# A change to a kernel

A Trainium2 kernel in raw Bass. Each change is traced through the code before it is run; then its result is given, and at the end why.

## The inputs

The reference program's inputs, by name, type and shape:

~~~text
L0_attn_x: float32 [8, 512, 128]
L0_attn_wq: float32 [128, 128]
L0_attn_bq: float32 [128]
L0_attn_wk: float32 [128, 128]
L0_attn_bk: float32 [128]
L0_attn_wv: float32 [128, 128]
L0_attn_bv: float32 [128]
L0_attn_wp: float32 [128, 128]
L0_attn_bp: float32 [128]
L0_ffn_weight: float32 [128, 128]
L0_ffn_bias: float32 [128]
~~~

## The kernel

This version passes the check below. Parts that the changes do not touch are left out, as marked.

~~~python
from contextlib import ExitStack
import numpy as np
import concourse.bass as bass
from concourse import mybir
F32 = mybir.dt.float32
F32R = mybir.dt.float32r
BF16 = mybir.dt.bfloat16
U32 = mybir.dt.uint32
ALU = mybir.AluOpType
ACT = mybir.ActivationFunctionType
X = mybir.AxisListType.X
P = 128
# ... lines 13 to 15 left out
LN_EPS = 1e-5
N_HEAD = 16
MAGIC = 1.5 * 2.0 ** 20
# ... lines 19 to 25 stand in the diff
    NP = H // 2
    NG = H // 4
    SLOTS = 10
    NB = C // BLOCK
    VW = 32
    assert C == P and D == 8 and NT == 4 and NG == 4 and B % 2 == 0
    q_dram = nc.dram_tensor("q_parts", (3, D, 2 * NP, T), F32).ap()
    k_dram = nc.dram_tensor("k_parts", (2, D, 2 * NP, T), F32).ap()
    with ExitStack() as ctx:
        def sb(name, shape, dt=F32):
            return ctx.enter_context(nc.sbuf_tensor(name, shape, dt))
        def ps(name, shape):
            return ctx.enter_context(nc.psum_tensor(name, shape, F32))
        def sem(name):
            return ctx.enter_context(nc.semaphore(name))
        tab = sb("tab", [P, 2 * T + 2 * P])
        cos, sin = tab[:, 0:T], tab[:, T:2 * T]
        ident = tab[:, 2 * T:2 * T + P]
# ... lines 44 to 51 stand in the diff
        half4 = sb("half4", [P, NT])
# ... lines 53 to 60 stand in the diff
        qs = [sb(f"qs{i}", [P, NP, T], F32R) for i in range(2)]
        ks = [sb(f"ks{i}", [P, NP, 2, T], F32R) for i in range(2)]
        val = [sb(f"val{i}", [P, NT, H, VW]) for i in range(2)]
        negmax = sb("negmax", [P, 2, 2, 2, NT])
        maxrow = sb("maxrow", [16, 2, P], F32R)
        prob = [sb(f"prob{i}", [P, SLOTS, T]) for i in range(2)]
# ... lines 67 to 85 left out
        x2 = sb("x2", [P, NT, P])
        max_ps = [ps(f"max_ps{i}", [P, T]) for i in range(3)]
        exp_ps = [ps(f"exp_ps{i}", [P, T]) for i in range(2)]
        val_ps = ps("val_ps", [P, T])
# ... lines 90 to 96 stand in the diff
        parts_out = [sem("q_parts_out"), sem("k_parts_out")]
        q_stacked = sem("q_stacked")
        k_stacked = sem("k_stacked")
        maxrow_in = sem("maxrow_in")
        stored = sem("stored")
        cleared_stacks = sem("cleared_stacks")
        ones_set = sem("ones_set")
        constants_set = sem("constants_set")
        masks_cast = sem("masks_cast")
# ... lines 106 to 111 stand in the diff
        max_full = sem("max_full")
        max_done = sem("max_done")
        exp_full = sem("exp_full")
# ... lines 115 to 142 left out
        nmr2_done = sem("nmr2_done")
        x2_done = sem("x2_done")
        block = ctx.enter_context(nc.Block())
# ... lines 146 to 172 stand in the diff
            return not is_at(b, B - 2, B - 1)
        def misc_order(b):
            first, last = is_at(b, 0), is_at(b, B - 1)
            order = []
            for (g, k), what in MISC:
                if what in FRONT and not has_front(b) or last and (what == "v" or what == "max" and g == NG - 1):
                    continue
                if what == "linear" and is_at(b, 1):
                    continue
                if first and (what in BACK or what == "y" and g == 0):
                    if what == "y_back":
                        order.append(((g, k), "weights"))
                    continue
                order.append(((g, k), what))
            return order
# ... lines 188 to 196 stand in the diff
            def emptied(self, eng):
                eng.wait_ge(self.free, self.before + 1)
# ... lines 199 to 226 stand in the diff
                sp.dma_start(qs[par][64 * s + 32:64 * s + 33, 2 * g:2 * g + 2, :].bitcast(F32),
                             maxrow[8 * s:8 * s + 8, g % 2, :].bitcast(F32)).then_inc(maxrow_in, 16)
        def load_residual(sp, b):
            if not (is_at(b, 0)):
                sp.wait_ge(mv1_done, b)
# ... lines 232 to 251 stand in the diff
                    part = r if which == 0 else 0
                    src = dram[part:part + 2, :, NP * s:NP * s + NP, :].rearrange("r d p t -> (r d) p t")
                    if which == 0:
                        sp.dma_start(qs[par][rows, :, :].bitcast(F32), src).then_inc(q_stacked, 16)
                    else:
                        sp.dma_start(ks[par][rows, :, s, :].bitcast(F32), src).then_inc(k_stacked, 16)
                if which == 0:
                    m = 64 * s + 32
                    sp.dma_start(qs[par][m:m + 1, :, :].bitcast(F32),
                                 ks[par][m + 8:m + 9, :, s, :].bitcast(F32)).then_inc(q_stacked, 16)
        def stack_ones(sp, par):
            sp.wait_ge(ones_set, 1)
# ... lines 264 to 306 stand in the diff
                body(i, 0)
                body(i + 1, 1)
            body(B - 2, 0)
            body(B - 1, 1)
# ... lines 311 to 317 stand in the diff
                use.take(pe)
# ... lines 319 to 331 stand in the diff
                    last = nc.tensor.matmul(use.ps[:, i * P:(i + 1) * P], source[:, i * P:(i + 1) * P],
                                            weights, start=True, stop=True)
                last.then_inc(use.full, 1)
# ... lines 335 to 340 stand in the diff
                if not (isinstance(n, int) and n < ago):
                    pe.wait_ge(max_done, n - ago + 1)
                if u < 4:
                    parts = [(u, 3, 0)]
                    diagonal, mask = bank[:, 3 * P:T], causal_bf[:, 0, :]
# ... lines 346 to 360 left out
            def softmax_bank(b, g, k, par):
                n = NG * SLOTS * b + SLOTS * g + k
                if k == 0:
                    pe.wait_ge(maxrow_in, 32 * (NG * b + g + 1))
# ... lines 365 to 372 left out
                for c, j, at in parts:
                    p, s = head(g, c)
                    last = nc.tensor.matmul(exp_ps[k % 2][:, at:at + T - j * P],
                                            ks[par][:, p, s, j * P:(j + 1) * P],
                                            qs[par][:, p, j * P:T], start=True, stop=True)
                last.then_inc(exp_full, 1)
            def value_part(b, g, j, par):
# ... lines 380 to 383 left out
                for c in range(4):
# ... lines 385 to 392 left out
                    last = nc.tensor.matmul(val_ps[32 * c:32 * c + VW, j * P:T],
                                            val[par][:, j, 4 * g + c, :], pr, start=j == 0, stop=j == 2,
                                            skip_group_check=True)
                if j == 2:
                    last.then_inc(val_full, 1)
            def turn_max(b, g, use):
                pe.wait_ge(max_done, SLOTS * (NG * b + g + 1))
                use.take(pe)
                nc.tensor.transpose(use.ps[0:16, 0:P], negmax[:, g % 2, :, :, :].rearrange("p s q i -> p (s q i)"),
                                    ident).then_inc(use.full, 1)
            def turn_y(b, g, use):
                pe.wait_ge(y_copied, NG * b + g + 1)
# ... lines 405 to 414 left out
            def linear(use, turned):
                turned.emptied(pe)
                token_rows(use, backT, fwT[:, :])
            def turn_weights(use):
                pe.wait_ge(fw_step, 12)
# ... lines 420 to 439 stand in the diff
                first = is_at(b, 0)
                order = dict(misc_order(b))
                for g in range(NG):
                    for k in range(SLOTS):
                        softmax_bank(b, g, k, par)
# ... lines 445 to 448 left out
                        if k in (0, 2, 4, 6) and not (first and g == 0):
# ... lines 450 to 452 left out
                            else:
                                value_part(b, g - 1, j, par)
                        what = order.get((g, k))
                        if what == "max":
                            turn_max(*((b, g + 1) if g < NG - 1 else (b + 1, 0)), misc_use(b, what, g))
# ... lines 458 to 469 stand in the diff
                            turn_y_back(misc_use(b, "y_back"), misc_use(b, "y", 0))
                        if what == "project":
                            project_out(misc_use(b, "project"), misc_use(b, "y_back"))
                        if what == "xd":
                            turn_xd(b - 1, misc_use(b, "xd"))
# ... lines 475 to 488 left out
            project_out(TAIL["project"], TAIL["y_back"])
            turn_xd(B - 1, TAIL["xd"])
            linear(TAIL["linear"], TAIL["xd"])
        @block.scalar
        def _(act):
# ... lines 494 to 503 stand in the diff
                use.filled(act)
                if not (is_at(b, 0) and g == 0):
                    act.wait_ge(maxrow_in, 32 * n)
                nc.scalar.activation(maxrow[:, g % 2, :], use.ps[0:16, 0:P], ACT.Copy).then_inc(use.free, 1)
            def exponentials(b, g, k):
                n = NG * SLOTS * b + SLOTS * g + k
                act.wait_ge(exp_full, n + 1)
                if k == 0 and not (is_at(b, 0) and g < 2):
                    act.wait_ge(val_full, NG * b + g - 1)
                nc.scalar.activation(prob[g % 2][:, k, :], exp_ps[k % 2][:, :], ACT.Exp,
                                     scale=EXP_SCALE).then_inc(exp_done, 1)
            def copy_y(b, g):
                n = NG * b + g
                act.wait_ge(val_full, n + 1)
                nc.scalar.activation(y_raw[:, g % 2, :], val_ps[:, :], ACT.Copy).then_inc(y_copied, 1)
            def norm(b, which, h, i, ready, done):
                if i == 0:
                    act.wait_ge(ready, b + 1)
                one = nc.scalar.activation(h[:, i, :], h[:, i, :], ACT.Identity,
                                           bias=nmr[:, which, i:i + 1], scale=rstd[:, which, i:i + 1])
                if i == NT - 1:
                    one.then_inc(done, 1)
            act.dma_start(tab[:, 2 * T:], tables[:, 2 * T:]).then_inc(first_in, 16)
# ... lines 527 to 541 stand in the diff
                    for k in range(SLOTS):
                        exponentials(b, g, k)
                        if order.get((g, k)) == "max":
                            if g < NG - 1:
                                max_rows(b, g + 1, misc_use(b, "max", g))
                            else:
                                max_rows(b + 1, 0, misc_use(b, "max", g))
# ... lines 549 to 556 stand in the diff
                                split_hi(b + 2, 1)
                        if is_at(b, 0):
                            if (g, k) == ACT_AT["y_back"]:
                                copy_misc(misc_use(b, "y_back"), fwT[:, :], P)
# ... lines 561 to 582 left out
            copy_misc(TAIL["xd"], backT[:, :])
            for i in range(NT):
                norm(B - 1, 1, x2, i, nmr2_done, x2_done)
        @block.vector
# ... lines 587 to 604 stand in the diff
                V.tensor_tensor(val[par][:, :, :, 0:D],
                                use.ps[:, :].rearrange("p (i h d) -> p i h d", i=NT, d=D), bias,
                                ALU.add).then_inc(use.free, 1)
            def row_maxima(b, g, u):
                dve.wait_ge(max_full, SLOTS * NG * b + SLOTS * g + u + 1)
                bank, _ = max_bank(g, u)
# ... lines 611 to 613 left out
                if u < 4:
                    p, h = u // 2, u % 2
                    reduce(nm[:, h, p, 3:4], bank[:, :]).then_inc(max_done, 1)
                elif u < 8:
                    p, h = (u - 4) // 2, u % 2
                    reduce(nm[:, h, p, 2:3], bank[:, 0:3 * P])
                    reduce(nm[:, h, p, 0:1], bank[:, 3 * P:T]).then_inc(max_done, 1)
# ... lines 621 to 623 left out
            def norm_y(b, g, use):
                use.filled(dve)
                src = use.ps[:, :].rearrange("p (i c w) -> p i c w", i=NT, w=VW)
                V.reciprocal(rden[:, :, :], src[:, :, :, D]).then_inc(rden_set, 1)
                dve.wait_ge(rden_set, NG * b + g + 1)
                r = rden[:, :, :].rearrange("p i (c a) -> p i c a", a=1).broadcast_to([P, NT, 4, D])
                V.tensor_tensor(y_tok[:, :, 4 * g:4 * g + 4, :], src[:, :, :, 0:D], r, ALU.mult)\
                    .then_inc(use.free, 1)
# ... lines 632 to 639 stand in the diff
                use.emptied(dve)
                for i in range(NT):
                    last = V.bn_stats(stats[:, which, i, :], h[:, i, :])
                last.then_inc(st_done, 1)
            def moments(b, which, st_done, mv_done):
                ready = b + 1
# ... lines 646 to 652 stand in the diff
                last.then_inc(mv_done, 1)
            def shift(b, which, rstd_done, done):
                dve.wait_ge(rstd_done, b + 1)
                V.scalar_tensor_tensor(nmr[:, which, :], mv[:, which, :, 0], -1.0, rstd[:, which, :],
                                       ALU.mult, ALU.mult).then_inc(done, 1)
            def block_scales(b):
# ... lines 659 to 665 left out
                V.reciprocal(mxi[:, :], mxs[:, :]).then_inc(mxi_done, 1)
            def binades(b):
# ... lines 668 to 670 left out
            def magic(b):
# ... lines 672 to 675 left out
            def lower(b):
# ... lines 677 to 679 left out
            def quantize_weights():
# ... lines 681 to 694 left out
                step(8, V.scalar_tensor_tensor(r, m, -MAGIC, r, ALU.mult, ALU.add))
                step(9, V.scalar_tensor_tensor(o, m, MAGIC_ODD, a, ALU.mult, ALU.add))
                step(10, V.scalar_tensor_tensor(o, m, -MAGIC_ODD, o, ALU.mult, ALU.add))
                step(11, V.tensor_tensor(o, o, r, ALU.min))
                step(12, V.tensor_tensor(o, o, spread(scl), ALU.mult))
# ... lines 700 to 711 stand in the diff
            for u in range(SLOTS):
                row_maxima(0, 1, u)
            def body(b, par):
                first, last = is_at(b, 0), is_at(b, B - 1)
                order = dict(misc_order(b))
                for g in range(NG):
                    for k in range(SLOTS):
                        if g < 2:
                            row_maxima(b, g + 2, k)
                        elif not last:
                            row_maxima(b + 1, g - 2, k)
# ... lines 723 to 731 stand in the diff
                            add_residual(b - 1, misc_use(b, "project"), x1, x_res, xb_done)
                        if what == "linear":
                            add_residual(b - 2, misc_use(b, "linear"), x2, x1_bias, x1b_done)
                        if not first:
                            if (g, k) == DVE_AT["stats1"]:
# ... lines 737 to 776 left out
            add_residual(B - 1, TAIL["linear"], x2, x1_bias, x1b_done)
            row_stats(B - 1, TAIL["linear"], 1, x2, st2_done)
            moments(B - 1, 1, st2_done, mv2_done)
            shift(B - 1, 1, rstd2_done, nmr2_done)
        @block.gpsimd
# ... lines 782 to 796 stand in the diff
                if not isinstance(n, int):
                    gp.reg_mov(ready_reg, ready)
                    ready = gp.snap(ready_reg)
                gp.wait_ge(masks_cast, 3)
                gp.wait_ge(exp_done, ready)
                pr = prob[g % 2]
                if m < 2:
                    at, pattern = pr[:, 2 * m:2 * m + 2, 0:P], [[0, 2], [1, P]]
                elif m < 4:
                    at, pattern = pr[:, 2 * m:2 * m + 2, 0:2 * P], [[0, 2], [0, 2], [1, P]]
                else:
                    at = pr[:, 8:10, :].rearrange("p j (w c) -> p (j w) c", c=2 * P)[:, :, 0:P]
# ... lines 809 to 811 left out
            def bias_residual(b):
                gp.wait_ge(res_loaded, 16 * (b + 1))
                if not (is_at(b, 0)):
                    gp.wait_ge(mv1_done, b)
                bias = brow[:, 1, :].rearrange("p (a c) -> p a c", a=1).broadcast_to([P, NT, P])
                G.tensor_tensor(x_res[:, :, :], x_res[:, :, :], bias, ALU.add).then_inc(xb_done, 1)
            def deviation(b, which, ready, mid, done):
                gp.wait_ge(ready, b + 1)
                G.tensor_tensor(vpe[:, which, :], mv[:, which, :, 1], eps4[:, :], ALU.add).then_inc(mid, 1)
                gp.wait_ge(mid, b + 1)
                G.tensor_tensor(rstd[:, which, :], vpe[:, which, :], half4[:, :], ALU.pow).then_inc(done, 1)
            def over_scales(b):
                gp.wait_ge(mxi_done, b + 1)
                inv = mxi[:, :].rearrange("p (n a) -> p n a", a=1).broadcast_to([P, NT * NB, BLOCK])
                G.tensor_tensor(xq[:, :, :], x1[:, :, :].rearrange("p i (n c) -> p (i n) c", c=BLOCK), inv,
                                ALU.mult).then_inc(xq_done, 1)
            def bias_x1(b):
                gp.wait_ge(x1_done, b + 1)
                if not (is_at(b, 0)):
                    gp.wait_ge(mv2_done, b)
                bias = brow[:, 2, :].rearrange("p (a c) -> p a c", a=1).broadcast_to([P, NT, P])
                G.tensor_tensor(x1_bias[:, :, :], x1[:, :, :], bias, ALU.add).then_inc(x1b_done, 1)
            def round_add(b, odd):
                gp.wait_ge(mag_done, b + 1)
                G.tensor_tensor(rnd[:, odd, :, :], xq[:, :, :], mag[:, odd, :, :], ALU.add).then_inc(add_done, 1)
            def round_sub(b, odd):
                gp.wait_ge(add_done, 2 * b + 1 + odd)
                G.tensor_tensor(rnd[:, odd, :, :], rnd[:, odd, :, :], mag[:, odd, :, :], ALU.subtract)\
                    .then_inc(rnd_done if odd else even_done, 1)
            def dequantize(b):
                gp.wait_ge(min_done, b + 1)
                s = mxs[:, :].rearrange("p (n a) -> p n a", a=1).broadcast_to([P, NT * NB, BLOCK])
                G.tensor_tensor(rnd[:, 1, :, :], rnd[:, 0, :, :], s, ALU.mult).then_inc(xd_done, 1)
            G.memset(qs[0][:, :, :].bitcast(F32), 0.0).then_inc(cleared_stacks, 1)
# ... lines 846 to 852 stand in the diff
            gp.wait_ge(first_in, 16 * N_FIRST)
# ... lines 854 to 867 stand in the diff
            def body(b, par):
                for g in range(NG):
                    for k in range(SLOTS):
                        if k % 2 == 1:
# ... lines 872 to 884 stand in the diff
                            if (g, k) == POOL_AT["deviation1"]:
                                deviation(b - 1, 0, mv1_done, vpe1_done, rstd1_done)
                            if (g, k) == POOL_AT["over_scales"]:
                                over_scales(b - 1)
                            if (g, k) == POOL_AT["add_even"]:
# ... lines 890 to 920 left out
def constants(T, C):
    D = C // N_HEAD
    half = D // 2
    i = np.arange(half, dtype=np.float32)
# ... lines 925 to 933 stand in the diff
def kernel(L0_attn_x, L0_attn_wq, L0_attn_bq, L0_attn_wk, L0_attn_bk, L0_attn_wv, L0_attn_bv, L0_attn_wp,
           L0_attn_bp, L0_ffn_weight, L0_ffn_bias):
    import concourse.bacc as bacc
    from concourse.bass_utils import run_bass_kernel_spmd
# ... lines 938 to 954 stand in the diff
           for n, a in arrays.items()]
    out = nc.dram_tensor("y", (B, T, C), F32, kind="ExternalOutput").ap()
    build_layer(nc, *aps, out)
    r = run_bass_kernel_spmd(nc, [arrays], core_ids=[0])
    return r.results[0]["y"]
~~~

## The check

Each version is built for the chip and then run in the instruction-level simulator with its race detector on. The run must end, and the outputs must be finite and agree with the reference within bounds. A version can fail by a data race, a semaphore race, a deadlock, NaN or inf, wrong values, a read of memory that it has not written, or a refusal by the build. The simulator fills memory that was never written with NaN and refuses most reads of bytes that still belong to an earlier tile.

## Change 1, to the kernel above

~~~diff
--- before.py
+++ after.py
@@ -19,7 +19,7 @@
 MAGIC_ODD = MAGIC + 0.125
 EXPONENT_BITS = 0x7F800000
 NEG = -3.0e38
-def build_layer(nc, x, proj_wT, ffn_w, bias_cols, bias_rows, tables, out):
+def build_layer(nc, x, xT_in, proj_wT, ffn_w, bias_cols, bias_rows, tables, out):
     B, T, C = x.shape
     H, D = N_HEAD, C // N_HEAD
     NT = T // P
@@ -44,8 +44,8 @@
         causal = tab[:, 2 * T + P:2 * T + 2 * P]
         ident_bf = sb("ident_bf", [P, P], BF16)
         causal_bf = sb("causal_bf", [P, 2, P], BF16)
-        wT = sb("wT", [P, 6, P])
-        WQ, WQS, WK, WKS, WV, WO = range(6)
+        wT = sb("wT", [P, 4, P])
+        WQ, WK, WV, WO = range(4)
         bcol = sb("bcol", [P, 4])
         brow = sb("brow", [P, 3, P])
         eps4 = sb("eps4", [P, NT])
@@ -53,8 +53,7 @@
         fw = sb("fw", [P, NB, BLOCK])
         fw_s = sb("fw_s", [P, 4, NB])
         fwT = sb("fwT", [P, P])
-        x_in = sb("x_in", [P, NT, P])
-        xT = sb("xT", [P, T])
+        xT = [sb(f"xT{i}", [P, T]) for i in range(2)]
         rot_a = sb("rot_a", [P, 2, T])
         rot_b = sb("rot_b", [P, 2, T])
         part_hi = sb("part_hi", [P, 2, T], F32R)
@@ -90,7 +89,7 @@
         misc_ps = [ps(f"misc{i}", [P, T]) for i in range(2)]
         first_in = sem("first_in")
         const_in = sem("const_in")
-        ones_in = sem("ones_in")
+        ones_in = [sem(f"ones_in{i}") for i in range(2)]
         fw_in = sem("fw_in")
         x_loaded = sem("x_loaded")
         res_loaded = sem("res_loaded")
@@ -106,6 +105,8 @@
         fw_step = sem("fw_step")
         misc_full = [sem(f"misc_full{i}") for i in range(2)]
         misc_free = [sem(f"misc_free{i}") for i in range(2)]
+        swapped = sem("swapped")
+        sine_done = sem("sine_done")
         rotated = sem("rotated")
         hi_done = sem("hi_done")
         lo_done = sem("lo_done")
@@ -146,27 +147,27 @@
         x_tiles = x.rearrange("b (i p) c -> b p i c", p=P)
         out_tiles = out.rearrange("b (i p) c -> b p i c", p=P)
         EXP_SCALE = float(np.float32(1.0 / np.sqrt(D)))
-        N_FIRST, N_CONST = 3, 3
+        N_FIRST, N_CONST = 4, 3
         PARTS_OUT = (16 * 3, 16 * 2)
         Q_STACKED, K_STACKED = 16 * 6, 16 * 4
-        MISC = [((0, 1), "linear"), ((0, 3), "max"), ((0, 7), "v"), ((0, 9), "y"),
-                ((1, 1), "y_back"), ((1, 3), "max"), ((1, 5), "project"), ((1, 7), "xT"), ((1, 9), "y"),
-                ((2, 1), "q"), ((2, 3), "max"), ((2, 5), "q_swap"), ((2, 7), "k"), ((2, 9), "y"),
-                ((3, 1), "k_swap"), ((3, 3), "max"), ((3, 8), "xd"), ((3, 9), "y")]
-        ACT_AT = {"y_back": (1, 1), "xT": (1, 8), "q_hi": (2, 9), "k_hi": (3, 5), "xd": (3, 8),
-                  "norm1": [(2, 0), (2, 1), (2, 2), (2, 3)], "norm2": [(0, 8), (0, 9), (1, 0), (1, 2)]}
-        DVE_AT = {"stats2": (0, 3), "moments2": (0, 4), "shift2": (0, 8),
-                  "stats1": (1, 6), "moments1": (1, 7), "shift1": (2, 0), "block_scales": (2, 4),
-                  "binades": (2, 6), "magic": (2, 8), "lower": (3, 4)}
-        POOL_AT = {"deviation2": (0, 6), "bias1": (1, 2), "deviation1": (1, 8), "over_scales": (2, 4),
-                   "q_sum": (2, 6), "add_even": (2, 8), "add_odd": (2, 9), "sub_even": (3, 0),
-                   "sub_odd": (3, 2), "q_lo": (3, 3), "k_sum": (3, 4), "dequantize": (3, 5),
-                   "k_lo": (3, 6), "bias2": (3, 8)}
-        FRONT = ["xT", "q", "q_swap", "k", "k_swap"]
+        MISC = [((0, 1), "linear"), ((0, 3), "max"), ((0, 5), "q"), ((0, 7), "v"), ((0, 9), "y"),
+                ((1, 1), "y_back"), ((1, 3), "max"), ((1, 5), "project"), ((1, 7), "k"), ((1, 9), "y"),
+                ((2, 3), "max"), ((2, 9), "y"),
+                ((3, 3), "max"), ((3, 8), "xd"), ((3, 9), "y")]
+        ACT_AT = {"q_swap": (0, 5), "k_swap": (1, 7), "y_back": (1, 1), "q_hi": (1, 4), "k_hi": (2, 5),
+                  "xd": (3, 8), "norm1": [(2, 0), (2, 1), (2, 2), (2, 3)],
+                  "norm2": [(0, 8), (0, 9), (1, 0), (1, 2)]}
+        DVE_AT = {"stats2": (0, 3), "moments2": (0, 4), "q_cos": (0, 6), "q_sin": (0, 7),
+                  "shift2": (0, 8), "stats1": (1, 6), "moments1": (1, 7), "k_cos": (1, 8),
+                  "k_sin": (2, 1), "shift1": (2, 0), "block_scales": (2, 4), "binades": (2, 6),
+                  "magic": (2, 8), "lower": (3, 3)}
+        POOL_AT = {"deviation2": (0, 6), "q_sum": (1, 0), "bias1": (1, 2), "q_lo": (1, 6),
+                   "deviation1": (1, 8), "k_sum": (2, 2), "over_scales": (2, 4), "k_lo": (2, 6),
+                   "add_even": (2, 8), "add_odd": (2, 9), "sub_even": (3, 0), "sub_odd": (3, 2),
+                   "dequantize": (3, 4), "bias2": (3, 6)}
+        FRONT = ["q", "k"]
         BACK = ["y_back", "project", "xd", "linear"]
-        N_BEFORE = 2 * len(FRONT) + 2
         FIRST_LOOPED, END_LOOPED = 2, B - 3
-        assert len(MISC) % 2 == 0
         def is_at(b, *ns):
             return isinstance(b, int) and b in ns
         def has_front(b):
@@ -188,9 +189,9 @@
         def place(what, g=None):
             return [at for at, w in MISC if w == what and g in (None, at[0])][0]
         class Use:
-            def __init__(self, at, batches=0):
+            def __init__(self, at, before):
                 self.bank, self.ps = at % 2, misc_ps[at % 2]
-                self.before = at // 2 + batches * (len(MISC) // 2)
+                self.before = at // 2 + before[at % 2]
                 self.full, self.free = misc_full[self.bank], misc_free[self.bank]
             def filled(self, eng):
                 eng.wait_ge(self.full, self.before + 1)
@@ -199,28 +200,34 @@
             def take(self, eng):
                 if not (isinstance(self.before, int) and self.before == 0):
                     eng.wait_ge(self.free, self.before)
+        BEFORE = {what: Use(i, (0, 0)) for i, what in enumerate(["q0", "k0", "v", "q1", "k1", "max"])}
+        def uses_before(b):
+            counts = [len(BEFORE)] + [len(misc_order(a)) for a in range(b)]
+            return [sum((n + 1 - bank) // 2 for n in counts) for bank in range(2)]
         def misc_use(b, what, g=None):
-            at = [w if p == place(what, g) else None for p, w in misc_order(b)]
-            at = [i for i, w in enumerate(at) if w is not None][0]
+            at = [place_at for place_at, _ in misc_order(b)].index(place(what, g))
             if isinstance(b, int):
-                return Use(N_BEFORE + sum(len(misc_order(a)) for a in range(b)) + at)
-            looped = N_BEFORE + sum(len(misc_order(a)) for a in range(FIRST_LOOPED))
-            return Use(looped + at, b - FIRST_LOOPED)
-        N_ALL = N_BEFORE + sum(len(misc_order(b)) for b in range(B))
-        TAIL = {what: Use(N_ALL + i)
+                return Use(at, uses_before(b))
+            looped = uses_before(FIRST_LOOPED)
+            return Use(at, [looped[bank] + (b - FIRST_LOOPED) * ((len(MISC) + 1 - bank) // 2) for bank in range(2)])
+        TAIL = {what: Use(i, uses_before(B))
                 for i, what in enumerate(["linear_before", "y", "y_back", "project", "xd", "linear"])}
-        BEFORE = [{what: Use(6 * f + i) for i, what in enumerate(FRONT)} for f in range(2)]
-        BEFORE_V, BEFORE_MAX = Use(5), Use(N_BEFORE - 1)
         def max_bank(g, u):
             m = SLOTS * (g % 2) + u
             before = [j for j in range(m - 2 * SLOTS, m) if (j % (2 * SLOTS)) % 3 == m % 3][-1]
             return max_ps[m % 3], m - before
         def head(g, c):
             return 2 * g + c // 2, c % 2
-        def load_x(sp, f, use=None):
-            if use is not None:
-                use.filled(sp)
-            sp.dma_start(x_in[:, :, :], x_tiles[f]).then_inc(x_loaded, 16)
+        def at_hand(eng, count):
+            if isinstance(count, int):
+                return count
+            reg = count_regs[0]
+            eng.reg_mov(reg, count)
+            return eng.snap(reg)
+        count_regs = [None]
+        def load_x(sp, f, par, use):
+            use.filled(sp)
+            sp.dma_start(xT[par][:, :], xT_in[f]).then_inc(x_loaded, 16)
         def send_max_rows(sp, b, g, use, par):
             use.emptied(sp)
             for s in range(2):
@@ -232,20 +239,21 @@
             sp.dma_start(x_res[:, :, :], x_tiles[b]).then_inc(res_loaded, 16)
         def write_parts(sp, f, which):
             dram = (q_dram, k_dram)[which]
-            if is_at(f, 1):
-                sp.wait_ge((q_stacked, k_stacked)[which], (Q_STACKED, K_STACKED)[which])
-            sp.wait_ge(lo_done, 2 * f + 1 + which)
+            ready = at_hand(sp, 2 * f + 1 + which)
+            if not is_at(f, 0):
+                sp.wait_ge((q_stacked, k_stacked)[which], (Q_STACKED, K_STACKED)[which] * f)
+            sp.wait_ge(lo_done, ready)
             for part, src in enumerate((part_hi[:, which, :].bitcast(F32), rot_b[:, which, :],
                                         part_hi[:, which, :].bitcast(F32))[:3 - which]):
-                sp.dma_start(dram[part].rearrange("d h t -> h d t"), src).then_inc(parts_out[which], 16)
+                sp.dma_start(dram[part].rearrange("d h t -> (d h) t"), src).then_inc(parts_out[which], 16)
         def stack(sp, f, par, which):
             dram = (q_dram, k_dram)[which]
-            if which == 0:
-                if isinstance(f, int) and f < 2:
-                    sp.wait_ge(cleared_stacks, 3 * (f + 1))
-                else:
-                    sp.wait_ge(exp_full, NG * SLOTS * (f - 1))
-            sp.wait_ge(parts_out[which], PARTS_OUT[which] * (f + 1))
+            arrived = at_hand(sp, PARTS_OUT[which] * (f + 1))
+            if is_at(f, 0, 1):
+                sp.wait_ge(cleared_stacks, 3 * (f + 1))
+            elif which == 0:
+                sp.wait_ge(exp_full, NG * SLOTS * (f - 1))
+            sp.wait_ge(parts_out[which], arrived)
             for s in range(2):
                 for r in range(2):
                     rows = slice(64 * s + 16 * r, 64 * s + 16 * r + 16)
@@ -264,43 +272,44 @@
             sp.wait_ge(cleared_stacks, 3 * (par + 1))
             for s in range(2):
                 m = 64 * s + 32
-                sp.dma_start(ks[par][m:m + 1, :, s, :].bitcast(F32), prob[0][0:NP, 0, :]).then_inc(ones_in, 16)
+                sp.dma_start(ks[par][m:m + 1, :, s, :].bitcast(F32), prob[0][0:NP, 0, :]).then_inc(ones_in[par], 16)
         def store(sp, b):
             sp.wait_ge(x2_done, b + 1)
             sp.dma_start(out_tiles[b], x2[:, :, :]).then_inc(stored, 16)
         @block.sync
         def _(sp):
-            load_x(sp, 0)
+            count_regs[0] = sp.alloc_register("count_at_hand")
+            sp.dma_start(xT[0][:, :], xT_in[0]).then_inc(first_in, 16)
             sp.dma_start(wT[:, :, :], proj_wT).then_inc(first_in, 16)
             sp.dma_start(tab[:, 0:2 * T], tables[:, 0:2 * T]).then_inc(const_in, 16)
-            load_x(sp, 1, BEFORE[0]["xT"])
+            sp.dma_start(xT[1][:, :], xT_in[1]).then_inc(x_loaded, 16)
             write_parts(sp, 0, 0)
             stack(sp, 0, 0, 0)
+            stack_ones(sp, 0)
             write_parts(sp, 1, 0)
-            stack_ones(sp, 0)
             write_parts(sp, 1, 1)
             stack_ones(sp, 1)
-            send_max_rows(sp, 0, 0, BEFORE_MAX, 0)
+            send_max_rows(sp, 0, 0, BEFORE["max"], 0)
             def body(b, par):
+                if has_front(b):
+                    load_x(sp, b + 2, par, BEFORE["v"] if is_at(b, 0) else misc_use(b - 1, "v"))
                 if not is_at(b, B - 1):
                     stack(sp, b + 1, 1 - par, 0)
                 send_max_rows(sp, b, 1, misc_use(b, "max", 0), par)
                 if not is_at(b, 0):
                     load_residual(sp, b - 1)
-                if has_front(b):
-                    load_x(sp, b + 2, misc_use(b - 1, "xT") if not is_at(b, 0) else BEFORE[1]["xT"])
                 if not is_at(b, B - 1):
                     stack(sp, b + 1, 1 - par, 1)
                 send_max_rows(sp, b, 2, misc_use(b, "max", 1), par)
+                if has_front(b):
+                    write_parts(sp, b + 2, 0)
                 if not is_at(b, 0, 1):
                     store(sp, b - 2)
                 send_max_rows(sp, b, 3, misc_use(b, "max", 2), par)
                 if has_front(b):
-                    write_parts(sp, b + 2, 0)
+                    write_parts(sp, b + 2, 1)
                 if not is_at(b, B - 1):
                     send_max_rows(sp, b + 1, 0, misc_use(b, "max", 3), 1 - par)
-                if has_front(b):
-                    write_parts(sp, b + 2, 1)
             body(0, 0)
             body(1, 1)
             with sp.Fori(FIRST_LOOPED, END_LOOPED, 2) as i:
@@ -311,7 +320,15 @@
             load_residual(sp, B - 1)
             store(sp, B - 2)
             store(sp, B - 1)
-            sp.wait_ge(stored, 16 * B)
+            sp.wait_ge(stored, 16 * B + 1)
+        def rotate_sum(eng, f, which):
+            eng.wait_ge(sine_done, 2 * f + 1 + which)
+            eng.tensor_tensor(rot_a[:, which, :], rot_a[:, which, :], rot_b[:, which, :], ALU.add)\
+                .then_inc(rotated, 1)
+        def split_lo(eng, f, which):
+            eng.wait_ge(hi_done, 2 * f + 1 + which)
+            eng.tensor_tensor(rot_b[:, which, :], rot_a[:, which, :], part_hi[:, which, :].bitcast(F32),
+                              ALU.subtract).then_inc(lo_done, 1)
         @block.tensor
         def _(pe):
             def transposes(use, src):
@@ -319,13 +336,12 @@
                 for i in range(NT):
                     last = nc.tensor.transpose(use.ps[:, i * P:(i + 1) * P], src(i), ident)
                 last.then_inc(use.full, 1)
-            def turn_x(f, use):
-                pe.wait_ge(x_loaded, 16 * (f + 1))
-                transposes(use, lambda i: x_in[:, i, :])
-            def project_front(use, w, turned):
-                turned.emptied(pe)
+            def project_front(f, use, w, par):
+                if not is_at(f, 0):
+                    pe.wait_ge(x_loaded, 16 * f)
                 use.take(pe)
-                nc.tensor.matmul(use.ps[:, :], wT[:, w, :], xT[:, :], start=True, stop=True).then_inc(use.full, 1)
+                nc.tensor.matmul(use.ps[:, :], wT[:, w, :], xT[par][:, :], start=True, stop=True)\
+                    .then_inc(use.full, 1)
             def token_rows(use, source, weights):
                 use.take(pe)
                 for i in range(NT):
@@ -335,6 +351,8 @@
             def score_unit(b, g, u, par):
                 n = SLOTS * NG * b + SLOTS * g + u
                 bank, ago = max_bank(g, u)
+                if u == 0 and g == 0 and is_at(b, 1):
+                    pe.wait_ge(ones_in[1], 16 * 2)
                 if u == 0:
                     pe.wait_ge(q_stacked, Q_STACKED * (b + 1))
                     pe.wait_ge(k_stacked, K_STACKED * (b + 1))
@@ -420,20 +438,17 @@
                 use.take(pe)
                 nc.tensor.transpose(use.ps[:, 0:P], fw_t[:, 3, :, :].rearrange("p n c -> p (n c)"),
                                     ident).then_inc(use.full, 1)
-            def fronts(f, uses):
-                for what, w in (("q", WQ), ("q_swap", WQS), ("k", WK), ("k_swap", WKS)):
-                    project_front(uses[what], w, uses["xT"])
             pe.wait_ge(first_in, 16 * N_FIRST)
-            turn_x(0, BEFORE[0]["xT"])
-            fronts(0, BEFORE[0])
-            token_rows(BEFORE_V, xT, wT[:, WV, :])
-            turn_x(1, BEFORE[1]["xT"])
-            fronts(1, BEFORE[1])
+            project_front(0, BEFORE["q0"], WQ, 0)
+            project_front(0, BEFORE["k0"], WK, 0)
+            token_rows(BEFORE["v"], xT[0], wT[:, WV, :])
+            project_front(1, BEFORE["q1"], WQ, 1)
+            project_front(1, BEFORE["k1"], WK, 1)
             pe.wait_ge(masks_cast, 3)
-            pe.wait_ge(ones_in, 16 * 4)
+            pe.wait_ge(ones_in[0], 16 * 2)
             for u in range(SLOTS):
                 score_unit(0, 0, u, 0)
-            turn_max(0, 0, BEFORE_MAX)
+            turn_max(0, 0, BEFORE["max"])
             for u in range(SLOTS):
                 score_unit(0, 1, u, 0)
             def body(b, par):
@@ -458,12 +473,9 @@
                         if what == "y":
                             turn_y(*((b, g - 1) if g > 0 else (b - 1, NG - 1)), misc_use(b, what, g))
                         if what == "v":
-                            token_rows(misc_use(b, "v"), xT, wT[:, WV, :])
-                        if what == "xT":
-                            turn_x(b + 2, misc_use(b, "xT"))
-                        if what in ("q", "q_swap", "k", "k_swap"):
-                            w = {"q": WQ, "q_swap": WQS, "k": WK, "k_swap": WKS}[what]
-                            project_front(misc_use(b, what), w, misc_use(b, "xT"))
+                            token_rows(misc_use(b, "v"), xT[1 - par], wT[:, WV, :])
+                        if what in ("q", "k"):
+                            project_front(b + 2, misc_use(b, what), WQ if what == "q" else WK, par)
                         if what == "weights":
                             turn_weights(misc_use(b, "y_back"))
                         if what == "y_back":
@@ -494,10 +506,15 @@
             def copy_misc(use, dst, width=T):
                 use.filled(act)
                 nc.scalar.activation(dst, use.ps[:, 0:width], ACT.Copy).then_inc(use.free, 1)
+            def swap(f, use, which):
+                use.filled(act)
+                if not is_at(f, 0):
+                    act.wait_ge(parts_out[which], PARTS_OUT[which] * f)
+                for to, at in ((0, 64), (64, 0)):
+                    last = nc.scalar.activation(rot_b[to:to + 64, which, :], use.ps[at:at + 64, :], ACT.Copy)
+                last.then_inc(swapped, 1)
             def split_hi(f, which):
                 act.wait_ge(rotated, 2 * f + 1 + which)
-                if not (is_at(f, 0)):
-                    act.wait_ge(parts_out[which], PARTS_OUT[which] * f)
                 nc.scalar.activation(part_hi[:, which, :], rot_a[:, which, :], ACT.Copy).then_inc(hi_done, 1)
             def max_rows(b, g, use):
                 n = NG * b + g
@@ -527,15 +544,17 @@
             act.dma_start(bcol[:, :], bias_cols).then_inc(first_in, 16)
             act.dma_start(brow[:, :, :], bias_rows).then_inc(const_in, 16)
             act.dma_start(fw[:, :, :], ffn_w.rearrange("o (n c) -> o n c", c=BLOCK)).then_inc(const_in, 16)
-            copy_misc(BEFORE[0]["xT"], xT[:, :])
+            swap(0, BEFORE["q0"], 0)
+            swap(0, BEFORE["k0"], 1)
             split_hi(0, 0)
             split_hi(0, 1)
             write_parts(act, 0, 1)
             stack(act, 0, 0, 1)
-            copy_misc(BEFORE[1]["xT"], xT[:, :])
+            swap(1, BEFORE["q1"], 0)
+            swap(1, BEFORE["k1"], 1)
             split_hi(1, 0)
             split_hi(1, 1)
-            max_rows(0, 0, BEFORE_MAX)
+            max_rows(0, 0, BEFORE["max"])
             def body(b, par):
                 order = dict(misc_order(b))
                 for g in range(NG):
@@ -549,8 +568,10 @@
                         if k == 7 and not (is_at(b, 0) and g == 0):
                             copy_y(*((b, g - 1) if g > 0 else (b - 1, NG - 1)))
                         if has_front(b):
-                            if (g, k) == ACT_AT["xT"]:
-                                copy_misc(misc_use(b, "xT"), xT[:, :])
+                            if (g, k) == ACT_AT["q_swap"]:
+                                swap(b + 2, misc_use(b, "q"), 0)
+                            if (g, k) == ACT_AT["k_swap"]:
+                                swap(b + 2, misc_use(b, "k"), 1)
                             if (g, k) == ACT_AT["q_hi"]:
                                 split_hi(b + 2, 0)
                             if (g, k) == ACT_AT["k_hi"]:
@@ -587,18 +608,20 @@
         def _(dve):
             V = nc.vector
             ready_reg = dve.alloc_register("stats_ready")
-            def rotate_part(f, use, which, sine):
-                use.filled(dve)
-                if not (is_at(f, 0)):
-                    dve.wait_ge(parts_out[which], PARTS_OUT[which] * f)
-                dst = (rot_b if sine else rot_a)[:, which, :]
-                w = 2 * which + sine
-                V.scalar_tensor_tensor(dst, use.ps[:, :], bcol[:, w:w + 1], sin if sine else cos,
+            def rotate_cos(f, use, which):
+                dve.wait_ge(swapped, 2 * f + 1 + which)
+                w = 2 * which
+                V.scalar_tensor_tensor(rot_a[:, which, :], use.ps[:, :], bcol[:, w:w + 1], cos,
                                        ALU.add, ALU.mult).then_inc(use.free, 1)
+            def rotate_sin(f, which):
+                dve.wait_ge(swapped, 2 * f + 1 + which)
+                w = 2 * which + 1
+                V.scalar_tensor_tensor(rot_b[:, which, :], rot_b[:, which, :], bcol[:, w:w + 1], sin,
+                                       ALU.add, ALU.mult).then_inc(sine_done, 1)
             def set_values(f, use, par):
                 use.filled(dve)
                 if isinstance(f, int) and f < 2:
-                    dve.wait_ge(constants_set, 3)
+                    dve.wait_ge(constants_set, 2)
                 else:
                     dve.wait_ge(val_full, NG * (f - 1))
                 bias = brow[:, 0, :].rearrange("p (a h d) -> p a h d", a=1, d=D).broadcast_to([P, NT, H, D])
@@ -632,8 +655,8 @@
             def add_residual(b, use, h, other, other_ready):
                 use.filled(dve)
                 dve.wait_ge(other_ready, b + 1)
-                if h is x2 and not is_at(b, 0):
-                    dve.wait_ge(stored, 16 * b)
+                if h is x2:
+                    dve.wait_ge(stored, 16 * b + 1)
                 V.tensor_tensor(h[:, :, :], use.ps[:, :].rearrange("p (i c) -> p i c", i=NT), other[:, :, :],
                                 ALU.add).then_inc(use.free, 1)
             def row_stats(b, use, which, h, st_done):
@@ -646,7 +669,7 @@
                 if not isinstance(b, int):
                     dve.reg_mov(ready_reg, ready)
                     ready = dve.snap(ready_reg)
-                dve.wait_ge(first_in, 16)
+                dve.wait_ge(first_in, 16 * N_FIRST)
                 dve.wait_ge(st_done, ready)
                 for i in range(NT):
                     last = V.bn_aggr(mv[:, which, i, :], stats[:, which, i, :])
@@ -700,12 +723,16 @@
             V.memset(ks[0][:, :, 0, :].bitcast(F32), 0.0).then_inc(cleared_stacks, 1)
             dve.wait_ge(first_in, 16 * N_FIRST)
             dve.wait_ge(const_in, 16 * N_CONST)
-            def rotations(f, uses):
-                for w, what in enumerate(("q", "q_swap", "k", "k_swap")):
-                    rotate_part(f, uses[what], w // 2, w % 2)
-            rotations(0, BEFORE[0])
-            set_values(0, BEFORE_V, 0)
-            rotations(1, BEFORE[1])
+            for which, use in enumerate((BEFORE["q0"], BEFORE["k0"])):
+                rotate_cos(0, use, which)
+                rotate_sin(0, which)
+                rotate_sum(dve, 0, which)
+            split_lo(dve, 0, 0)
+            split_lo(dve, 0, 1)
+            set_values(0, BEFORE["v"], 0)
+            for which, use in enumerate((BEFORE["q1"], BEFORE["k1"])):
+                rotate_cos(1, use, which)
+                rotate_sin(1, which)
             quantize_weights()
             for u in range(SLOTS):
                 row_maxima(0, 0, u)
@@ -723,9 +750,12 @@
                         what = order.get((g, k))
                         if what == "y":
                             norm_y(*((b, g - 1) if g > 0 else (b - 1, NG - 1)), misc_use(b, "y", g))
-                        if what in ("q", "q_swap", "k", "k_swap"):
-                            w = ("q", "q_swap", "k", "k_swap").index(what)
-                            rotate_part(b + 2, misc_use(b, what), w // 2, w % 2)
+                        if has_front(b):
+                            for which, name in enumerate("qk"):
+                                if (g, k) == DVE_AT[name + "_cos"]:
+                                    rotate_cos(b + 2, misc_use(b, name), which)
+                                if (g, k) == DVE_AT[name + "_sin"]:
+                                    rotate_sin(b + 2, which)
                         if what == "v":
                             set_values(b + 1, misc_use(b, "v"), 1 - par)
                         if what == "project":
@@ -782,15 +812,6 @@
         def _(gp):
             G = nc.gpsimd
             ready_reg = gp.alloc_register("mask_ready")
-            def rotate_sum(f, which, plain, swapped):
-                plain.emptied(gp)
-                swapped.emptied(gp)
-                G.tensor_tensor(rot_a[:, which, :], rot_a[:, which, :], rot_b[:, which, :], ALU.add)\
-                    .then_inc(rotated, 1)
-            def split_lo(f, which):
-                gp.wait_ge(hi_done, 2 * f + 1 + which)
-                G.tensor_tensor(rot_b[:, which, :], rot_a[:, which, :], part_hi[:, which, :].bitcast(F32),
-                                ALU.subtract).then_inc(lo_done, 1)
             def mask(b, g, m):
                 n = NG * SLOTS * b + SLOTS * g
                 ready = n + 2 * m + 2
@@ -846,7 +867,7 @@
             G.memset(ks[0][:, :, 1, :].bitcast(F32), 0.0).then_inc(cleared_stacks, 1)
             G.memset(prob[0][0:NP, 0, :], 1.0).then_inc(ones_set, 1)
             G.memset(eps4[:, :], LN_EPS).then_inc(constants_set, 1)
-            G.memset(half4[:, :], -0.5).then_inc(constants_set, 1)
+            G.memset(half4[:, :], -0.5).then_inc(stored, 1)
             for v in val:
                 last = G.memset(v[:, :, :, D:VW], 1.0)
             last.then_inc(constants_set, 1)
@@ -854,14 +875,10 @@
             G.tensor_copy(ident_bf[:, :], ident).then_inc(masks_cast, 1)
             for w in range(2):
                 G.tensor_copy(causal_bf[:, w, :], causal).then_inc(masks_cast, 1)
-            rotate_sum(0, 0, BEFORE[0]["q"], BEFORE[0]["q_swap"])
-            split_lo(0, 0)
-            rotate_sum(0, 1, BEFORE[0]["k"], BEFORE[0]["k_swap"])
-            split_lo(0, 1)
-            rotate_sum(1, 0, BEFORE[1]["q"], BEFORE[1]["q_swap"])
-            rotate_sum(1, 1, BEFORE[1]["k"], BEFORE[1]["k_swap"])
-            split_lo(1, 0)
-            split_lo(1, 1)
+            rotate_sum(gp, 1, 0)
+            rotate_sum(gp, 1, 1)
+            split_lo(gp, 1, 0)
+            split_lo(gp, 1, 1)
             for h in range(2):
                 G.memset(ks[1][:, :, h, :].bitcast(F32), 0.0).then_inc(cleared_stacks, 1)
             G.memset(qs[1][:, :, :].bitcast(F32), 0.0).then_inc(cleared_stacks, 1)
@@ -872,13 +889,13 @@
                             mask(b, g, k // 2)
                         if has_front(b):
                             if (g, k) == POOL_AT["q_sum"]:
-                                rotate_sum(b + 2, 0, misc_use(b, "q"), misc_use(b, "q_swap"))
+                                rotate_sum(gp, b + 2, 0)
                             if (g, k) == POOL_AT["k_sum"]:
-                                rotate_sum(b + 2, 1, misc_use(b, "k"), misc_use(b, "k_swap"))
+                                rotate_sum(gp, b + 2, 1)
                             if (g, k) == POOL_AT["q_lo"]:
-                                split_lo(b + 2, 0)
+                                split_lo(gp, b + 2, 0)
                             if (g, k) == POOL_AT["k_lo"]:
-                                split_lo(b + 2, 1)
+                                split_lo(gp, b + 2, 1)
                         if not is_at(b, 0):
                             if (g, k) == POOL_AT["bias1"]:
                                 bias_residual(b - 1)
@@ -925,9 +942,10 @@
     theta = (np.float32(1.0) / np.power(np.float32(10000.0), np.float32(2.0) * i / np.float32(D))).astype(np.float32)
     angle = np.arange(T, dtype=np.float32)[:, None] * theta[None, :]
     c, s = np.cos(angle).astype(np.float32), np.sin(angle).astype(np.float32)
-    d = np.arange(C) % D
-    cos = c[:, d // 2].T
-    sin = s[:, d // 2].T * np.where(d % 2 == 0, -1.0, 1.0).astype(np.float32)[:, None]
+    p = np.arange(C)
+    d2, odd = p % (C // 2) // N_HEAD, p // (C // 2)
+    cos = c[:, d2].T
+    sin = s[:, d2].T * np.where(odd == 0, -1.0, 1.0).astype(np.float32)[:, None]
     ident = np.eye(C, dtype=np.float32)
     causal = np.where(np.arange(C)[None, :] > np.arange(C)[:, None], np.float32(NEG), np.float32(0.0))
     return np.ascontiguousarray(np.concatenate([cos, sin, ident, causal], axis=1).astype(np.float32))
@@ -938,17 +956,18 @@
     x = np.ascontiguousarray(L0_attn_x)
     B, T, C = x.shape
     D = C // N_HEAD
-    o = np.arange(C)
-    order = ((o % 64) // D * 2 + o // 64) * D + o % D
+    p = np.arange(C)
+    head = 2 * (p % (N_HEAD // 2)) + p % N_HEAD // (N_HEAD // 2)
+    order = head * D + 2 * (p % (C // 2) // N_HEAD) + p // (C // 2)
     swapped = order ^ 1
     wq, wk, wv, wp = (np.asarray(w) for w in (L0_attn_wq, L0_attn_wk, L0_attn_wv, L0_attn_wp))
     bq, bk = np.asarray(L0_attn_bq), np.asarray(L0_attn_bk)
     proj = np.ascontiguousarray(np.stack(
-        [wq[order].T, wq[swapped].T, wk[order].T, wk[swapped].T, wv.T, wp.T], axis=1))
+        [wq[order].T, wk[order].T, wv.T, wp.T], axis=1))
     cols = np.ascontiguousarray(np.stack([bq[order], bq[swapped], bk[order], bk[swapped]], axis=1))
     rows = np.ascontiguousarray(np.broadcast_to(
         np.stack([np.asarray(L0_attn_bv), np.asarray(L0_attn_bp), np.asarray(L0_ffn_bias)])[None], (P, 3, C)))
-    arrays = {"x": x, "proj_wT": proj, "ffn_w": np.ascontiguousarray(L0_ffn_weight), "bias_cols": cols,
+    arrays = {"x": x, "xT": np.ascontiguousarray(x.transpose(0, 2, 1)), "proj_wT": proj, "ffn_w": np.ascontiguousarray(L0_ffn_weight), "bias_cols": cols,
               "bias_rows": rows, "tables": constants(T, C)}
     nc = bacc.Bacc("TRN2", target_bir_lowering=False, num_devices=1)
     aps = [nc.dram_tensor(n, a.shape, mybir.dt.from_np(a.dtype), kind="ExternalInput").ap()
~~~

### Trace

1. Hunks in order.
- `wT` shrinks to 4 planes. `x_in` goes, and `xT` becomes two [P, T] buffers.
- `ones_in` becomes two semaphores. `swapped` and `sine_done` are new.
- `N_FIRST` becomes 4. MISC, ACT_AT, DVE_AT and POOL_AT are rescheduled, with 15 misc uses per full body. `Use` counts per bank.
- `load_x`, `write_parts` and `stack` get new waits, `stack_ones` increments `ones_in[par]`, and the DRAM layout becomes `(d h)`.
- The SP prologue and body are reordered. `rotate_sum` and `split_lo` are shared by DVE and Pool.
- PE projects straight from `xT[par]`. PE waits for `ones_in[0]` first and for `ones_in[1]` at batch 1.
- ACT gains `swap`, and `split_hi` loses its parts_out wait. DVE gets `rotate_cos` and `rotate_sin`.
- The `half4` memset now increments `stored`, and `constants_set` is awaited at 2. Tables and host permutation change.

2. Startup counts. `first_in` gets xT[0], wT, tab tail and bcol: 4 × 16 = 64 = 16 * N_FIRST. `const_in` gets tab head, brow and fw: 48. `x_loaded` is 16 after xT[1] and 32 after f=2, matching `pe.wait_ge(x_loaded, 16 * f)`. Could f=2's load satisfy the wait for f=1? SP reaches `load_x(sp, 2, ...)` only after `send_max_rows(sp, 0, 0, BEFORE["max"], 0)`, whose emptied wait follows PE's k1. No.

3. Misc banks. BEFORE indices 0 to 5 are q0/0, k0/1, v/0, q1/1, k1/0, max/1, three per bank. A body of n uses adds (n+1)//2 to bank 0 and n//2 to bank 1. For a full body that is 8 and 7, and the looped formula gives the same. Two bodies meeting on bank 0 only makes the second `take` wait for the first's free. Each q/k use is freed once, by `rotate_cos`. ACT reads that PSUM first, and DVE starts after `swapped`, so the free also covers ACT.

4. xT reuse. `load_x(2, par 0)` waits for v filled. In PE order v follows q0 and k0, and PE matmuls complete in program order. In body 1, the load of f=3 into xT[1] waits for body 0's v, which reads `xT[1 - par]` = xT[1]. In body 2, f=4 into xT[0] waits for body 1's v. The chain holds in the loop; at B-2 v still runs and the q/k uses vanish with `has_front`.

5. Rotation chain for batch f. `swap` waits `parts_out` = PARTS_OUT * f, so the DMAs reading rot_b and part_hi of f-1 have ended. That also replaces the wait dropped from `split_hi`, since ACT runs it later. `swapped`, `sine_done`, `rotated`, `hi_done` and `lo_done` each step 2f+1, 2f+2. `rotated` and `lo_done` pass from DVE (1, 2) to Pool (3, 4). Pool needs `sine_done` 3, which DVE raises only after both `split_lo(dve, 0, *)`. The hand-over is ordered. In-body order q_cos (0,6), q_sin (0,7), q_sum (1,0), q_hi (1,4), q_lo (1,6) runs forwards, and so does k. The ScalarE copies between partitions 64..127 and 0..63 use legal start partitions.

6. Layout. Partition p holds head 2*(p%8)+(p%16)//8 and d = 2*((p%64)//16)+p//64. Adding 64 flips d's low bit, which is `order ^ 1`. The sine sign is -1 for the lower half, which is even d. In DRAM column p%16 = 8s + head//2, matching `NP * s:NP * s + NP`. The permuted d order is common to q and k. Values agree.

7. DRAM parts. `write_parts(f)` waits q_stacked 96f or k_stacked 64f before overwriting. The stacks of f-1 are issued earlier by SP, or by ACT for k of 0. On ACT, `stack(act, 0, 0, 1)` needs parts_out[1] = 32 from its own preceding DMAs. No cycle appears in the prologue.

8. `stored`. Pool adds 1, stores add 16. `add_residual` for x2 at b=0 waits 1; no store can precede it, because stores wait for x2_done. At b=1 it waits 17 and the end waits 16B+1, so the arithmetic holds. The Trainium skill on DMA asks for a dedicated semaphore that is 0 at first DMA use, and this one is 1. Whether the builder or simulator enforces that is not printed, so it remains a risk. `half4` itself is covered: the later val memset on Pool increments `constants_set`, which DVE awaits at 2 before mv1_done can lead Pool to `deviation`.

9. `ones_in`. The source of both calls is `prob[0][0:NP, 0, :]`, through `sp.dma_start(ks[par][m:m + 1, :, s, :].bitcast(F32), prob[0][0:NP, 0, :])`. For par 1, SP waits `cleared_stacks` 6, issues two reads of prob[0] slot 0, and raises ones_in[1] to 32. Who overwrites slot 0 first? ACT's `exponentials(0, 0, 0)` writes `prob[g % 2][:, k, :]` = prob[0] slot 0, on all 128 partitions. It waits `exp_full` 1 only, since b=0 and g<2 skips val_full.

10. Does exp_full 1 imply that the par 1 reads ended? PE's printed waits before it include masks_cast 3, `pe.wait_ge(ones_in[0], 16 * 2)`, q_stacked 96, k_stacked 64 and maxrow_in 32. The removed wait `pe.wait_ge(ones_in, 16 * 4)` covered both pairs. The new `ones_in[1]` wait sits under `u == 0 and g == 0 and is_at(b, 1)`. Row maxima for batch 1 are consumed in body 0 from g=2, so this wait comes two groups after the overwrite. Lines 365 to 372 are left out and cannot be relied on.

11. Could maxrow_in close it? SP issues `send_max_rows(0, 0)` after `stack_ones(sp, 1)`, but issuing is not finishing. The Trainium skill's DMA page says completion is not FIFO per issuing engine, since copies use different numbers of SDMA engines and nothing orders DMAs across them. The par 1 copy reads prob[0] on 8 partitions and the row copy is a different shape, so the full count of ones_in[1] would prove those reads done, and the row copy's count likely does not. The write of exponentials over ones still being read has no printed ordering. ks[1]'s own destination is protected; its source is not.

12. Weighing. Rotation, xT, misc counts and layout close. The mixed `stored` semaphore is a lesser risk. The first fault met would be the unordered pair: the `stack_ones(sp, 1)` DMA read of prob[0] slot 0 against ACT's first Exp write, in group 0 of batch 0. In time the DMA probably ends early, so values may be right, but a race detector that follows semaphores should report it. The forecast is a data race. The remaining doubt is whether the detector takes one queue as ordered.

Verdict before the run: it fails with a data race (chance of passing: 24 in 100).

### Result

The version passed the check.

## Why change 1 passed

A near version failed with a data race:

~~~text
RaceCondition: Single-core race (core 0)
WRITE(ks0) without proper synchronization with prior op WRITE(ks0) which is Pool instruction #6, but this WRITE is only synchronized with Pool instructions through #4. The current op is SDMA packets on HWDGE queue of Activation (qActDynamicHW) engines 0,1,2,3,4,5,6,7,8,9,10,11,12,13,14,15 (#8 on engine 0).
Prior Instruction I-5744 :  PL Memset out=[dt.float32@ks0_set+512:[[8192, 128], [1024, 8], [1, 512]]] mode=Const constant=0  update:S[cleared_stacks]++1
[cut]
~~~

From that version to this one:

~~~diff
--- before.py
+++ after.py
@@ -250,9 +250,8 @@
             dram = (q_dram, k_dram)[which]
             arrived = at_hand(sp, PARTS_OUT[which] * (f + 1))
-            if which == 0:
-                if isinstance(f, int) and f < 2:
-                    sp.wait_ge(cleared_stacks, 3 * (f + 1))
-                else:
-                    sp.wait_ge(exp_full, NG * SLOTS * (f - 1))
+            if is_at(f, 0, 1):
+                sp.wait_ge(cleared_stacks, 3 * (f + 1))
+            elif which == 0:
+                sp.wait_ge(exp_full, NG * SLOTS * (f - 1))
             sp.wait_ge(parts_out[which], arrived)
             for s in range(2):
~~~

The place that breaks most easily is the first K stack, issued from ACT: `stack(act, 0, 0, 1)` writes `ks[0]`, whose `s=1` half Pool clears with `G.memset(ks[0][:, :, 1, :].bitcast(F32), 0.0)`. Before the change, `split_lo(0, 1)` ran on Pool after those memsets, so `lo_done` and then `parts_out` also stood for the cleared stack. The change moves batch 0's sum and split to DVE, so that chain no longer passes through Pool.

The near version waited for `cleared_stacks` only under `which == 0`. Its message names a `Memset` of `ks0_set+512` against a write from the Activation queue, ordered only through Pool #4 while the memset is #6. This version waits under `if is_at(f, 0, 1):` for both kinds. At f=0 the count of 3 is `qs[0]` and the `s=1` half by Pool and the `s=0` half by DVE, all three needed. The rule comes from the code and the message: the DMA must be ordered behind the memsets. The old chain through Pool did that before the change, and here the memsets' own semaphore does.

The `prob[0]` read of `stack_ones(sp, 1)` was not reported. The likely reason is that the checker credits SP queue order: `send_max_rows` follows it on the same queue and leads through `maxrow_in` to the first Exp. The DMA page says completion is not FIFO per issuing engine, so on a chip queue order alone does not prove this; not run.

The trace in hindsight. Steps 10 to 12 found no full wait between the par 1 ones copy and `exponentials(0, 0, 0)`. Of a wait for the full count of `ones_in[1]` that is correct. Step 12 then assumed that the detector asks for that wait; it left that as a doubt yet ranked the race first. The path `stack_ones(sp, 1)`, `send_max_rows(sp, 0, 0, BEFORE["max"], 0)`, `pe.wait_ge(maxrow_in, ...)`, `exp_full` was in print, and steps 9 to 11 named all of its links. Step 11 rejected its queue-order link because completion is not FIFO per issuing engine, without counting whether these two copies use different numbers of SDMA engines.

Step 7 looked at `stack(act, 0, 0, 1)` but named only `parts_out`. It never asked who clears `ks[0]`, nor that moving `split_lo` from Pool to DVE removes the order with Pool's memsets. `sp.wait_ge(cleared_stacks, 3 * (f + 1))` under `is_at(f, 0, 1)` closes this, and the diff shows it.

The lesser risk in step 8 stands in this version: `stored` is 1 at its first DMA use, against the page's rule of 0. The checker did not object, and nothing was run on a chip.

To carry over. When a producer moves to another engine, list what its old engine had done before it, such as clearing memsets, and find the wait that now covers each. Judge DMA order on one issuing queue by the SDMA engines that the two copies use and by whether the later copy's full count is waited for.
